# A change to a kernel

A Trainium2 kernel in raw Bass. Each change is traced through the code before it is run; then its result is given, and at the end why.

## The inputs

From the reference program:

~~~python
kernel_name = 'mk_adj_resnorm_d2_adj_r2_625ab3'
~~~

The reference program's inputs, by name, type and shape:

~~~text
x: float32 [8, 1024, 256]
adj: float32 [8, 1024, 1024]
L0_gnn_W1: float32 [512, 256]
L0_gnn_b1: float32 [512]
L0_gnn_gamma: float32 [512]
L0_gnn_beta: float32 [512]
L0_gnn_W2: float32 [256, 512]
L0_gnn_b2: float32 [256]
L1_gnn_W: float32 [256, 512]
~~~

## The kernel

This version passes the check below. Parts that the changes do not touch are left out, as marked.

~~~python
from contextlib import ExitStack
import concourse.bass as bass
from concourse import mybir
F32 = mybir.dt.float32
F32R = mybir.dt.float32r
BF16 = mybir.dt.bfloat16
ALU = mybir.AluOpType
ACT = mybir.ActivationFunctionType
P = 128
NORM_EPS = 1e-5
DEG_EPS = 1e-6
TINY = 1.1754944e-38
PRODUCT_BANKS = {
    "S1": (0, 1, 2, 3, 4, 5, 7, 6),
    "S2": (2, 3, 4, 5),
    "P": (0, 6, 2, 0, 6, 4, 2, 0),
    "M": (1, 7, 3, 1, 7, 5, 3, 1),
    "Q": (6, 7, 4, 5, 6, 7, 4, 5),
    "S3": (0, 1, 2, 3, 4, 5, 0, 1),
    "S4": (2, 3, 4, 5, 0, 1, 2, 3),
    "V": (4, 0, 2, 4, 0, 2, 4, 0),
    "VM": (5, 1, 3, 5, 1, 3, 5, 1),
    "L": (2, 3, 4, 5, 0, 1, 2, 3),
}
SPLIT = 4096.0
ROUND_DOWN = 1.0 - 0.5 / SPLIT
TRANSPOSE_BANKS = (6, 7)
N_BANKS = 8
Q_FIRST = 5
ROW_BANKS = (0, 1)
ROW_BEHIND = 0
T_SLOTS = 3
FIRST_DN_AT = (4, 6)
X1_SLOTS = 3
H_EARLY = 5
X1_IN_H = 6
DN_IN_Q = {5: (0,), 6: (1,)}
DN_BEFORE = {4: (4,), 5: (5,), 7: (6,)}
def graph_net(nc, x, adj, W1, b1, gamma, beta, W2, b2, WL, out):
    B, C, D = x.shape
    DH = W1.shape[0]
    NT = C // P
    ND = D // P
    NH = DH // P
    CH = 512
    NCH = C // CH
    assert NCH == 2 and NT == 8 and ND == 2 and NH == 4
    Q = 32
    NB = P // Q
    RB = C // NB
    assert RB == Q * NT
    DP = D + 2
    YP = 2 * D + 1
    NJ = NCH * NH
    NSQ = NCH * (NH - 1)
    BETWEEN = {1: ("gamma",), NT - 3: ("W1", "W1"), NT - 2: ("W2", "W2"), NT - 1: ("WL", "WL")}
    N_SIDE = TRANSPOSE_BANKS[0]
    set_of = {}
    def add_set(name, part):
        tb = TRANSPOSE_BANKS[0 if name == "bW2" else len(set_of) % 2]
        set_of[name, part] = tb, sum(other == tb for other, _ in set_of.values())
# ... lines 62 to 71 left out
    IN_B = 16 * NB
# ... lines 73 to 76 left out
    def add_job(stage, tile):
        if stage in PRODUCT_BANKS:
            bank = PRODUCT_BANKS[stage][tile]
        else:
            bank = TRANSPOSE_BANKS[turn[0] % 2]
            turn[0] += 1
        bank_of[stage, tile] = bank
        nth[stage, tile] = fills[bank]
        fills[bank] += 1
    for e in range(NT):
        add_job("S1", e)
    for j in range(NCH * ND):
        add_job("S2", j)
# ... lines 90 to 94 left out
    for stage in ("S3", "S4"):
        for e in range(NT):
            add_job(stage, e)
    for i in range(NT + 1):
        if i < NT:
            add_job("TX", i)
        if i > 0:
            add_job("V", i - 1)
            add_job("VM", i - 1)
    for i in range(NT):
        add_job("L", i)
    ctx = ExitStack()
    with ctx:
        at = [(nc.sbuf_base + 63) // 64 * 64]
        def place(name, shape, dt, offset=None):
            n = 4 if dt != BF16 else 2
            for d in shape[1:]:
                n *= d
            if offset is None:
                offset = at[0]
                at[0] += (n + 63) // 64 * 64
            return nc.alloc_sbuf_tensor_at(name, shape, dt, offset=offset), offset, offset + (n + 63) // 64 * 64
        raw, raw_at, _ = place("raw", [P, NT, C], F32)
        H, H_at, _ = place("H", [P, NT, C], F32R)
        adjT, _, _ = place("adjT", [P, NT, C], F32)
        HT, HT_at, _ = place("HT", [P, NT, C], F32R)
        x_hi, _, _ = place("x_hi", [P, NT, DP], F32R)
        x_lo, x_lo_at, _ = place("x_lo", [P, NT, D], F32R)
        m_hi, m_hi_at, _ = place("m_hi", [P, NT, D], F32R)
        m_lo, m_lo_at, _ = place("m_lo", [P, NT, D], F32R)
        x_in, _, _ = place("x_in", [P, NT, D], F32)
        xres, xres_at, _ = place("xres", [P, NT, D], F32)
        w_row, _, _ = place("w_row", [P, C], F32)
        W1_high, _, _ = place("W1_high", [P, ND, DH], F32R)
        W1_low, _, _ = place("W1_low", [P, ND, DH], F32R)
        W1_cross, _, _ = place("W1_cross", [P, ND, DH], F32R)
        gW2T, _, _ = place("gW2T", [P, NH, D + 1], F32)
        WLT, _, _ = place("WLT", [P, ND, 2 * D], F32)
        ssum_0, _, _ = place("ssum_0", [P, CH], F32)
        b2_row, _, _ = place("b2_row", [P, D], F32)
        bW2_row, _, _ = place("bW2_row", [P, D], F32)
        q_f32, q_at, _ = place("q_f32", [P, 2, D], F32)
        ident, _, _ = place("ident", [P, P], F32)
        small, _, _ = place("small", [P, 24, NT], F32)
        z_high, _, nxt = place("z_high", [P, ND, C], F32R, raw_at)
        z_f32, _, _ = place("z_f32", [P, ND, C], F32, nxt)
        z_low, _, nxt = place("z_low", [P, ND, C], F32R, nxt)
        z_cross, _, nxt = place("z_cross", [P, ND, C], F32R, nxt)
        hpre, hpre_at, nxt = place("hpre", [P, T_SLOTS, CH], F32, nxt)
        ssum_1, _, nxt = place("ssum_1", [P, CH], F32, nxt)
        ssum = (ssum_0, ssum_1)
        hT, _, _ = place("hT", [P, NH, C], F32, m_hi_at)
        assert nxt <= raw_at + 4 * NT * C
        adjB, _, _ = place("adjB", [P, NT, NB, RB], F32, raw_at)
        diagonals, _, nxt = place("diagonals", [P, NT, P], F32, raw_at)
        ones, _, _ = place("ones", [P, P], F32, nxt)
        yv, _, nxt = place("yv", [P, NT, YP], F32, HT_at)
        o_f32, _, nxt = place("o_f32", [P, 2, D], F32, nxt)
        unread_Q, _, _ = place("unread_Q", [P, C], BF16, hpre_at + 4 * CH * (T_SLOTS - 1))
        unread, _, _ = place("unread", [P, C], BF16, q_at)
        WL_high, _, nxt = place("WL_high", [P, ND, 2 * D], F32R, x_lo_at)
        WL_low, _, nxt = place("WL_low", [P, ND, 2 * D], F32R, nxt)
        assert nxt <= x_lo_at + 4 * NT * D
        WL_cross = [x_hi[:, 2 * d:2 * d + 2, 0:D] for d in range(ND)]
        x1_high = [x_hi[:, 2 * ND + n, 0:D] for n in range(X1_SLOTS)]
        x1_low, _, nxt = place("x1_low", [P, X1_SLOTS, D], F32R, H_at + 4 * C * X1_IN_H)
        x1_cross, _, nxt = place("x1_cross", [P, X1_SLOTS, D], F32R, nxt)
        assert nxt <= H_at + 4 * C * NT and 2 * ND + X1_SLOTS <= NT
        W1n, _, nxt = place("W1n", [P, NH, D], F32, m_hi_at)
        W2n, _, nxt = place("W2n", [P, ND, DH], F32, nxt)
        WLn, _, nxt = place("WLn", [P, ND, 2 * D], F32, nxt)
        beta_row, _, nxt = place("beta_row", [P, DH], F32, nxt)
        bW2_wide, _, nxt = place("bW2_wide", [P, ND, P], F32, nxt)
        gamma_n, _, nxt = place("gamma_n", [P, P], F32, nxt)
        mean_n, _, nxt = place("mean_n", [P, P], F32, nxt)
        assert nxt <= m_lo_at + 4 * NT * D and m_lo_at == m_hi_at + 4 * NT * D
        W2_mean, W2_sum = ssum_0[:, 0:D], ssum_0[:, D:2 * D]
        W1T, _, _ = place("W1T", [P, ND, DH], F32, xres_at)
        def col(n):
            return small[:, n, :]
        (dn, dn_pos, dn_safe, dn_inv, rDn, be_safe, rBe, deg_safe, rdeg, std_h, rstd_h, std_1, rstd_1,
         std_o, rstd_o, gb, shift_1, shift_o) = (col(n) for n in (*range(16), 18, 19))
        gamma_c, b1_c, bW2_c, eps_c = gb[:, 0:NH], gb[:, NH:2 * NH], small[:, 20, 0:ND], small[:, 16, 0:1]
        zero_c = small[:, 23, 0:1]
        stats, _, _ = place("stats", [P, NT, 6], F32)
        mv, _, _ = place("mv", [P, 3, NT, 2], F32)
        assert NT >= 2 * NH and at[0] <= nc.sbuf_usable_end, (at[0], nc.sbuf_usable_end)
        psum = ctx.enter_context(nc.psum_tensor("bank", [P, N_BANKS, 512], F32))
        banks = [psum[:, n, :] for n in range(N_BANKS)]
        def sem(name):
            return ctx.enter_context(nc.semaphore(name))
        bank_full = [sem(f"bank_full{n}") for n in range(N_BANKS)]
        bank_empty = [sem(f"bank_empty{n}") for n in range(N_BANKS)]
        raw_loaded = [sem(f"raw_loaded{n}") for n in range(NT // 2)]
        adjB_loaded = [sem(f"adjB_loaded{n}") for n in range(NT)]
        first_rows_loaded = [sem(f"first_rows_loaded{n}") for n in range(NT)]
        first_x_loaded = [sem(f"first_x_loaded{n}") for n in range(NT // 2)]
        adjT_ready, first_x_hi = (sem(n) for n in ("adjT_ready", "first_x_hi"))
        x_loaded, w_loaded, W2_loaded, W1_loaded, WL_loaded, gamma_loaded, beta_loaded, bias_loaded, table_loaded = (
            sem(n) for n in ("x_loaded", "w_loaded", "W2_loaded", "W1_loaded", "WL_loaded",
                              "gamma_loaded", "beta_loaded", "bias_loaded",
                              "table_loaded"))
        row_stored, row_loaded = sem("row_stored"), sem("row_loaded")
        ones_set, diagonals_done, row_full = sem("ones_set"), sem("diagonals_done"), sem("row_full")
        first_row_done = sem("first_row_done")
        rDn_dram = nc.dram_tensor("rDn_row", [C], F32)
        ident_zero, ident_ready, zero_ready, eps_ready, ones_ready, x_split, x_hi_done, xb_part, xb_ready = (
            sem(n) for n in ("ident_zero", "ident_ready", "zero_ready", "eps_ready", "ones_ready", "x_split", "x_hi_done",
                             "xb_part", "xb_ready"))
        q_hi_done, q_split, y_ones = (sem(n) for n in ("q_hi_done", "q_split", "y_ones"))
        H_ready, HT_ready, dn_ready, rDn_part, rDn_ready = (
            sem(n) for n in ("H_ready", "HT_ready", "dn_ready", "rDn_part", "rDn_ready"))
        be_done, rBe_ready, m_hi_done = (sem(n) for n in ("be_done", "rBe_ready", "m_hi_done"))
        relu_done, squared, squares_summed, msq_done = (
            sem(n) for n in ("relu_done", "squared", "squares_summed", "msq_done"))
# ... lines 210 to 229 left out
        def bank(stage, tile):
            return banks[bank_of[stage, tile]]
        def full(stage, tile, b):
            n = bank_of[stage, tile]
            return bank_full[n], b * fills[n] + (setup_fills[n] + nth[stage, tile] + 1)
        def emptied(stage, tile, b):
            n = bank_of[stage, tile]
            return bank_empty[n], b * fills[n] + (setup_empties[n] + nth[stage, tile] + 1)
        def free(stage, tile, b):
            n = bank_of[stage, tile]
            return bank_empty[n], b * fills[n] + (setup_empties[n] + nth[stage, tile])
        def set_full(name, part):
            tb, turn = set_of[name, part]
            return bank_full[tb], turn + 1
        def set_empty(name, part):
            tb, turn = set_of[name, part]
            return bank_empty[tb], turn + 1
        def set_bank(name, part):
            return banks[set_of[name, part][0]]
        def fills_bank(ins, stage, tile):
            ins.then_inc(bank_full[bank_of[stage, tile]], 1)
        def empties_bank(ins, stage, tile):
            ins.then_inc(bank_empty[bank_of[stage, tile]], 1)
        def over_graphs(eng, graph):
            with eng.Fori(0, B - 1) as b:
                graph(b, True)
            graph(B - 1, False)
        def store_run(queue, t, a):
            n = a * RB + t * Q
            queue.dma_start(out[B - 1, n:n + Q, :], xres[a * Q:(a + 1) * Q, t, :]).then_inc(out_stored, 16)
        block = ctx.enter_context(nc.Block())
        @block.sync
        def _(sp):
            def load_graph(b):
                for j in range(NT // 2):
                    if j == 0:
                        sp.wait_ge(*full("M", NJ - 1, b - 1))
                    elif j == NT // 2 - 1:
                        sp.wait_ge(*full("Q", NT - 1, b - 1))
                        sp.wait_ge(dn_ready, b * NT + len(DN_IN_Q))
                    for a in range(NB):
                        sp.dma_start(raw[a * Q:(a + 1) * Q, 2 * j:2 * j + 2, :],
                                     adj[b, a * RB + 2 * j * Q:a * RB + (2 * j + 2) * Q, :]
                                     .rearrange("(t r) e -> r t e", r=Q)).then_inc(raw_loaded[j], 16)
            def load_first_rows(t):
                sp.dma_start(raw[:, t, :], adj[0, t * P:(t + 1) * P, :]).then_inc(first_rows_loaded[t], 16)
            def load_first_x(j):
                sp.dma_start(x_in[:, 2 * j:2 * j + 2, :],
                             x[0, 2 * j * P:(2 * j + 2) * P, :].rearrange("(t p) d -> p t d", p=P))\
                  .then_inc(first_x_loaded[j], 16)
            def load_adjB(b, t):
                rows = adj[b, :, :].rearrange("(k t r) e -> t r k e", k=NB, t=NT)
                for a in range(NB):
                    sp.dma_start(adjB[a * Q:(a + 1) * Q, t, :, :], rows[t, :, :, a * RB:(a + 1) * RB])\
                      .then_inc(adjB_loaded[t], 16)
            def load_x(b):
                for a in range(NB):
                    sp.dma_start(x_in[a * Q:(a + 1) * Q, :, :],
                                 x[b, a * RB:(a + 1) * RB, :].rearrange("(t r) d -> r t d", r=Q)).then_inc(x_loaded, 16)
            def load_w(b):
                sp.dma_start(w_row[:, :], adj[b, 0, :].partition_broadcast(P)).then_inc(w_loaded, 16)
# ... lines 291 to 342 left out
        def _(pool):
            nc.gpsimd.memset(ident[:, :], 0.0).then_inc(ident_zero, 1)
            nc.gpsimd.memset(x_hi[:, :, D:DP].bitcast(F32), 1.0).then_inc(ones_ready, 1)
            nc.gpsimd.memset(eps_c, NORM_EPS).then_inc(eps_ready, 1)
            nc.gpsimd.memset(zero_c, 0.0).then_inc(zero_ready, 1)
# ... lines 348 to 350 left out
            pool.wait_ge(ident_zero, 1)
            nc.gpsimd.affine_select(out=ident[:, :], in_=ident[:, :], compare_op=ALU.not_equal, fill=1.0,
                                    base=0, pattern=[[-1, P]], channel_multiplier=1).then_inc(ident_ready, 1)
            def split_x(b):
                pool.wait_ge(x_hi_done, b)
                for t in range(NT):
                    nc.gpsimd.tensor_tensor(x_lo[:, t, :], x_in[:, t, :], x_hi[:, t, 0:D].bitcast(F32), ALU.subtract)\
                      .then_inc(x_split, 1)
            pool.wait_ge(W2T_scaled, NH // 2)
            for part in range(NH // 2):
                pool.wait_ge(*set_empty("W2", part))
            for k in range(1, NH):
                if k > 1:
                    pool.wait_ge(W2_summed, k - 1)
                nc.gpsimd.tensor_tensor(W2_sum, gW2T[:, 0, 0:D] if k == 1 else W2_sum, gW2T[:, k, 0:D], ALU.add)\
                  .then_inc(W2_summed, 1)
            pool.wait_ge(W2_mean_done, 1)
# ... lines 368 to 370 left out
            def residual(b):
                for t in range(NT):
                    nc.gpsimd.tensor_tensor(xres[:, t, :], x_in[:, t, :], x_in[:, t, :], ALU.add).then_inc(xb_part, 1)
                add_b2(b)
            def add_b2(b):
                for t in range(NT):
                    pool.wait_ge(xb_part, b * NT + t + 1)
                    nc.gpsimd.tensor_tensor(xres[:, t, :], xres[:, t, :], b2_row[:, :], ALU.add).then_inc(xb_ready, 1)
            def shift_of(norm, which, rstd, shift, scaled, done, i, b):
                pool.wait_ge(rstd_done[norm], b * NT + i + 1)
                nc.gpsimd.tensor_tensor(shift[:, i:i + 1], mv[:, which, i, 0:1], rstd[:, i:i + 1], ALU.mult)                  .then_inc(scaled, 1)
                pool.wait_ge(scaled, b * NT + i + 1)
                nc.gpsimd.tensor_tensor(shift[:, i:i + 1], zero_c, shift[:, i:i + 1], ALU.subtract).then_inc(done, 1)
            def graph(b, more, first=False):
# ... lines 385 to 390 left out
                for j in range(NJ):
                    if j % NH > 0:
                        pool.wait_ge(squared, b * NJ + j + 1)
                        if j % NH > 1:
                            pool.wait_ge(squares_summed, b * NSQ + j // NH * (NH - 1) + j % NH - 1)
                        nc.gpsimd.tensor_tensor(ssum[j // NH][:, :], ssum[j // NH][:, :], hpre[:, j % T_SLOTS, :], ALU.add)\
                          .then_inc(squares_summed, 1)
                for i in range(NT):
                    pool.wait_ge(q_hi_done, b * NT + i + 1)
                    nc.gpsimd.tensor_tensor(x_lo[:, i, :], q_f32[:, i % 2, :], x_hi[:, i, 0:D].bitcast(F32),
                                            ALU.subtract).then_inc(q_split, 1)
                if first:
# ... lines 403 to 414 left out
                def take_x1_cross(i):
                    pool.wait_ge(*emptied("TX", i, b))
                    n = i % X1_SLOTS
                    nc.gpsimd.tensor_tensor(x1_cross[:, n, :], x1_high[n].bitcast(F32),
                                            x1_low[:, n, :].bitcast(F32), ALU.subtract).then_inc(x1_cross_done, 1)
# ... lines 420 to 437 left out
        def _(act):
# ... lines 439 to 444 left out
            def split_x_hi(b):
                act.wait_ge(x_loaded, b * IN_B)
                nc.scalar.activation(x_hi[:, :, 0:D], x_in[:, :, :], ACT.Copy).then_inc(x_hi_done, 1)
            def split_first_x_hi(j):
                act.wait_ge(first_x_loaded[j], 16)
                nc.scalar.activation(x_hi[:, 2 * j:2 * j + 2, 0:D], x_in[:, 2 * j:2 * j + 2, :], ACT.Copy)\
                  .then_inc(first_x_hi, 1)
            def take_weight(name, part, target):
                act.wait_ge(*set_full(name, part))
                nc.scalar.activation(target, set_bank(name, part)[:, :], ACT.Copy)\
                  .then_inc(bank_empty[set_of[name, part][0]], 1)
            def scale_W2(part):
                act.wait_ge(*set_empty("gamma", 0))
                act.wait_ge(*set_full("W2", part))
                k = 2 * part
                nc.scalar.activation(gW2T[:, k, 0:D], set_bank("W2", part)[:, 0:D], ACT.Copy,
                                     scale=gamma_c[:, k:k + 1]).then_inc(W2T_scaled, 1)
                nc.scalar.activation(gW2T[:, k + 1, 0:D], set_bank("W2", part)[:, D:2 * D], ACT.Copy,
                                     scale=gamma_c[:, k + 1:k + 2]).then_inc(bank_empty[set_of["W2", part][0]], 1)
            def take_m_hi(stage, e, b, n):
                act.wait_ge(*full(stage, e, b))
                act.wait_ge(rBe_ready, b * NT + (e + 1 if stage == "S1" else NT))
                nc.scalar.activation(m_hi[:, e, :], bank(stage, e)[:, 0:D], ACT.Identity, scale=rBe[:, e:e + 1])\
                  .then_inc(m_hi_done, 1)
            def root(norm, which, std, i, b):
                act.wait_ge(var_done[norm], b * NT + i + 1)
                nc.scalar.activation(std[:, i:i + 1], mv[:, which, i, 1:2], ACT.Sqrt, bias=eps_c)\
                  .then_inc(std_done[norm], 1)
            def take_adjT(c, half):
                act.wait_ge(*set_full("adj", (c, half)))
                nc.scalar.activation(adjT[:, half * 4:half * 4 + 4, c * P:(c + 1) * P],
                                     set_bank("adj", (c, half))[:, :].rearrange("p (k c) -> p k c", c=P), ACT.Copy)\
                  .then_inc(bank_empty[set_of["adj", (c, half)][0]], 1)
            def take_set(name, part):
                if name == "W1":
                    take_weight("W1", part, W1T[:, part, :])
                elif name == "WL":
                    take_weight("WL", part, WLT[:, part, :])
                elif name == "W2":
                    scale_W2(part)
                else:
                    act.wait_ge(*set_full("gamma", 0))
                    nc.scalar.activation(gb, set_bank("gamma", 0)[:, 0:2 * NH], ACT.Copy)\
                      .then_inc(bank_empty[set_of["gamma", 0][0]], 1)
# ... lines 489 to 498 left out
            for e in range(NT):
                take_m_hi("S1", e, 0, e)
                if e == N_SIDE - 1:
                    for d in range(ND):
# ... lines 503 to 512 left out
            def store_rDn(b):
                act.wait_ge(rDn_ready, b + 1)
                act.wait_ge(row_loaded, b * 16)
                act.dma_start(rDn_dram.rearrange("(t p) -> p t", p=P), rDn, allow_slow_non_contiguous=True).then_inc(row_stored, 16)
            def load_rDn_row(b):
                act.wait_ge(row_stored, b * 16)
                act.dma_start(w_row[:, :], rDn_dram[:].partition_broadcast(P)).then_inc(row_loaded, 16)
# ... lines 520 to 523 left out
            def graph(b, more):
                def take_z_high(ch, d):
                    cols = slice(ch * CH, (ch + 1) * CH)
                    act.wait_ge(*emptied("S2", ch * ND + d, b))
                    nc.scalar.activation(z_high[:, d, cols], z_f32[:, d, cols], ACT.Copy,
                                         scale=ROUND_DOWN).then_inc(z_high_done, 1)
                    nc.scalar.activation(z_cross[:, d, cols], z_f32[:, d, cols], ACT.Copy,
                                         scale=SPLIT * ROUND_DOWN).then_inc(z_high_scaled, 1)
                def add_b1(j):
                    act.wait_ge(*full("P", j, b))
                    if j >= T_SLOTS and (j - T_SLOTS) % NH > 0:
                        act.wait_ge(squares_summed, b * NSQ + (j - T_SLOTS) // NH * (NH - 1) + (j - T_SLOTS) % NH)
                    elif j >= T_SLOTS:
                        act.wait_ge(relu_done, b * NJ + j - T_SLOTS + 1)
                    empties_bank(nc.scalar.activation(hpre[:, j % T_SLOTS, :], bank("P", j)[:, :], ACT.Identity,
                                                      scale=1.0 + 1.0 / SPLIT, bias=b1_c[:, j % NH:j % NH + 1]), "P", j)
                def take_relu(j):
                    act.wait_ge(*emptied("M", j, b))
                    nc.scalar.activation(hT[:, j % NH, j // NH * CH:(j // NH + 1) * CH], hpre[:, j % T_SLOTS, :], ACT.Relu)\
                      .then_inc(relu_done, 1)
                def square_mean(i):
                    act.wait_ge(*full("Q", i, b))
                    nc.scalar.activation(mv[:, 0, i, 0:1], bank("Q", i)[:, D:D + 1], ACT.Square).then_inc(msq_done, 1)
                def take_x_hi(i):
                    act.wait_ge(*emptied("Q", i, b))
                    nc.scalar.activation(x_hi[:, i, 0:D], q_f32[:, i % 2, :], ACT.Copy).then_inc(q_hi_done, 1)
                act.wait_ge(HT_ready, b * NT + NT)
                act.wait_ge(dn_ready, b * NT + NT)
                for d in range(ND):
# ... lines 553 to 574 left out
                def centre_rows(norm, rstd, shift, done, i):
                    act.wait_ge(done, b * NT + i + 1)
                    nc.scalar.activation(xres[:, i, :], xres[:, i, :], ACT.Identity,
                                         scale=rstd[:, i:i + 1], bias=shift[:, i:i + 1]).then_inc(normed[norm], 1)
                def take_x1(i):
                    n = i % X1_SLOTS
                    act.wait_ge(*full("TX", i, b))
                    nc.scalar.activation(x1_high[n], bank("TX", i)[:, 0:D], ACT.Copy, scale=ROUND_DOWN)\
                      .then_inc(x1_high_done, 1)
                    nc.scalar.activation(x1_cross[:, n, :], bank("TX", i)[:, 0:D], ACT.Copy, scale=SPLIT * ROUND_DOWN)\
                      .then_inc(x1_scaled, 1)
# ... lines 586 to 591 left out
                for i in range(NT):
# ... lines 593 to 596 left out
                    if i == 1:
                        centre_rows("1", rstd_1, shift_1, shift_1_done, NT - 1)
                    act.wait_ge(*full("V", i, b))
                    empties_bank(nc.scalar.activation(yv[:, i, 0:2 * D], bank("V", i)[:, :], ACT.Copy,
                                                      scale=1.0 + 1.0 / SPLIT), "V", i)
                if more:
                    act.wait_ge(*full("VM", NT - 1, b))
                    split_x_hi(b + 1)
                    load_rDn_row(b + 1)
# ... lines 606 to 619 left out
                if more:
                    for e in range(NT):
                        take_m_hi("S1", e, b + 1, e)
            over_graphs(act, graph)
        @block.vector
        def _(dve):
            def build_first_H(c):
                dve.wait_ge(first_rows_loaded[c], 16)
                nc.vector.tensor_scalar(H[:, c, :], raw[:, c, :], 0.0, None, ALU.not_equal).then_inc(H_ready, 1)
            def build_H_tile(c, b):
                dve.wait_ge(raw_loaded[c // 2], b * IN_B)
                nc.vector.tensor_scalar(H[:, c, :].rearrange("p (t k r) -> p t k r", t=NT, k=NB),
                                        raw[:, c, :].rearrange("p (k t r) -> p t k r", k=NB, t=NT), 0.0, None,
                                        ALU.not_equal).then_inc(H_ready, 1)
            def sum_Dn(c, b, into, loaded):
                dve.wait_ge(*loaded)
                if c == 0:
                    dve.wait_ge(w_loaded, b * 16 + 16)
                else:
                    dve.wait_ge(dn_ready, b * NT + c)
                nc.vector.scalar_tensor_tensor(out=into[:, :], in0=raw[:, c, :], scalar=0.0, in1=w_row[:, :],
                                               op0=ALU.not_equal, op1=ALU.mult,
                                               accum_out=dn[:, c:c + 1]).then_inc(dn_ready, 1)
            def build_rDn(b):
                dve.wait_ge(dn_ready, b * NT + NT)
                nc.vector.tensor_scalar(dn_pos, dn, 0.0, None, ALU.is_gt).then_inc(rDn_part, 1)
                nc.vector.tensor_scalar(dn_safe, dn, TINY, None, ALU.max).then_inc(rDn_part, 1)
                dve.wait_ge(rDn_part, b * 3 + 2)
                nc.vector.reciprocal(dn_inv, dn_safe).then_inc(rDn_part, 1)
                dve.wait_ge(rDn_part, b * 3 + 3)
                nc.vector.tensor_tensor(rDn, dn_inv, dn_pos, ALU.mult).then_inc(rDn_ready, 1)
            def inverse_root(norm, std, rstd, i, b):
                dve.wait_ge(std_done[norm], b * NT + i + 1)
                nc.vector.reciprocal(rstd[:, i:i + 1], std[:, i:i + 1]).then_inc(rstd_done[norm], 1)
            def centre(norm, which, rows, rstd, i, b):
                dve.wait_ge(rstd_done[norm], b * NT + i + 1)
                nc.vector.tensor_scalar(rows, rows, mv[:, which, i, 0:1], rstd[:, i:i + 1],
                                        ALU.subtract, ALU.mult).then_inc(normed[norm], 1)
            def moments(norm, which, src, i, b):
                nc.vector.bn_stats(stats[:, i, :], src)
                dve.drain()
                nc.vector.bn_aggr(mv[:, which, i, :], stats[:, i, :]).then_inc(var_done[norm], 1)
            def take_m_lo(stage, e, b, n):
                dve.wait_ge(m_hi_done, b * (2 * NT) + (n + 1))
                empties_bank(nc.vector.scalar_tensor_tensor(
                    out=m_lo[:, e, :], in0=bank(stage, e)[:, 0:D], scalar=rBe[:, e:e + 1],
                    in1=m_hi[:, e, :].bitcast(F32), op0=ALU.mult, op1=ALU.subtract), stage, e)
            def build_HT_columns(c):
                for half in range(2):
                    dve.wait_ge(*set_empty("adj", (c, half)))
                nc.vector.tensor_scalar(HT[:, :, c * P:(c + 1) * P], adjT[:, :, c * P:(c + 1) * P], 0.0, None,
                                        ALU.not_equal).then_inc(HT_ready, 1)
            def transpose_blocks(t, b):
                dve.wait_ge(adjB_loaded[t], (b - 1) * (16 * NB) + 16 * NB)
                nc.vector.transpose(adjT[:, :, t * P:(t + 1) * P],
                                    adjB[:, t, :, :].rearrange("p k (j c) -> p j k c", c=Q)).then_inc(adjT_ready, 1)
            def build_HT_rows(k, b):
                dve.wait_ge(adjT_ready, (b - 1) * NT + NT)
                nc.vector.tensor_scalar(HT[:, k, :], adjT[:, k, :], 0.0, None, ALU.not_equal).then_inc(HT_ready, 1)
            for n in range(N_SIDE):
                nc.vector.memset(banks[n][:, 0:1], 0.0).then_inc(bank_empty[n], 1)
            def sum_bW2():
                dve.wait_ge(W2_loaded, 16)
                dve.wait_ge(beta_loaded, 16)
                dve.wait_ge(dn_ready, 3)
                for o in range(ND):
                    if o > 0:
                        dve.wait_ge(bW2_summed, o)
                    nc.vector.scalar_tensor_tensor(out=unread[:, 0:DH], in0=W2n[:, o, :], scalar=1.0,
                                                   in1=beta_row[:, :], op0=ALU.mult, op1=ALU.mult,
                                                   accum_out=bW2_c[:, o:o + 1]).then_inc(bW2_summed, 1)
                for o in range(ND):
                    dve.wait_ge(bW2_summed, o + 1)
                    nc.vector.tensor_copy(bW2_wide[:, o, :], bW2_c[:, o:o + 1].to_broadcast([P, P]))\
                      .then_inc(bW2_wide_done, 1)
            def take_rBe(e, b):
                dve.wait_ge(*full("S1", e, b))
                nc.vector.tensor_scalar(be_safe[:, e:e + 1], bank("S1", e)[:, D:D + 1], 1.0, None, ALU.max)\
                  .then_inc(be_done, 1)
                dve.wait_ge(be_done, b * NT + e + 1)
                nc.vector.reciprocal(rBe[:, e:e + 1], be_safe[:, e:e + 1]).then_inc(rBe_ready, 1)
            def take_first_rBe():
                for e in range(N_SIDE):
                    dve.wait_ge(*full("S1", e, 0))
                nc.vector.tensor_scalar(be_safe[:, 0:N_SIDE], psum[:, 0:N_SIDE, D:D + 1].rearrange("p e c -> p (e c)"),
                                        1.0, None, ALU.max).then_inc(be_done, N_SIDE)
                dve.wait_ge(be_done, N_SIDE)
                nc.vector.reciprocal(rBe[:, 0:N_SIDE], be_safe[:, 0:N_SIDE]).then_inc(rBe_ready, N_SIDE)
            def take_W1_low(d):
                dve.wait_ge(W1_high_done, d + 1)
                nc.vector.tensor_tensor(W1_low[:, d, :], W1T[:, d, :], W1_high[:, d, :].bitcast(F32),
                                        ALU.subtract).then_inc(W1_low_done, 1)
            def take_W1_cross(d):
                dve.wait_ge(W1_low_done, d + 1)
                nc.vector.scalar_tensor_tensor(out=W1_cross[:, d, :], in0=W1_low[:, d, :].bitcast(F32), scalar=-SPLIT,
                                               in1=W1_high[:, d, :].bitcast(F32), op0=ALU.mult, op1=ALU.add)\
                  .then_inc(W1_cross_done, 1)
            def split_first_x_lo(tiles):
                for t in tiles:
                    nc.vector.tensor_tensor(x_lo[:, t, :], x_in[:, t, :], x_hi[:, t, 0:D].bitcast(F32), ALU.subtract)\
                      .then_inc(x_split, 1)
            for c in range(NT):
                build_first_H(c)
                if c % 2 == 0:
                    dve.wait_ge(first_x_hi, c // 2 + 1)
                    split_first_x_lo((c, c + 1))
                if c >= 2:
                    build_HT_columns(c - 2)
                if c in FIRST_DN_AT:
                    sum_Dn(FIRST_DN_AT.index(c), 0, unread, (first_rows_loaded[FIRST_DN_AT.index(c)], 16))
            sum_Dn(2, 0, unread, (first_rows_loaded[2], 16))
            sum_bW2()
            for t in (3, 4):
                sum_Dn(t, 0, unread, (first_rows_loaded[t], 16))
            take_first_rBe()
            take_m_lo("S1", 0, 0, 0)
            build_HT_columns(NT - 2)
            take_m_lo("S1", 1, 0, 1)
            build_HT_columns(NT - 1)
            for e in range(2, N_SIDE):
                take_m_lo("S1", e, 0, e)
            sum_Dn(5, 0, unread, (first_rows_loaded[5], 16))
            for e in range(N_SIDE, NT):
                take_rBe(e, 0)
                sum_Dn(e, 0, unread, (first_rows_loaded[e], 16))
                take_m_lo("S1", e, 0, e)
            build_rDn(0)
            nc.vector.memset(ones[:, :], 1.0).then_inc(ones_set, 1)
            dve.wait_ge(rDn_ready, 1)
            dve.wait_ge(ident_ready, 1)
            nc.vector.tensor_tensor(diagonals[:, :, :], ident[:, :].unsqueeze(1).to_broadcast([P, NT, P]),
                                    rDn.unsqueeze(2).to_broadcast([P, NT, P]), ALU.mult).then_inc(diagonals_done, 1)
            for d in range(ND):
                take_W1_low(d)
            for d in range(ND):
                take_W1_cross(d)
            def graph(b, more):
                dve.wait_ge(rDn_ready, b + 1)
                def scale_z(ch, d):
                    cols = slice(ch * CH, (ch + 1) * CH)
                    dve.wait_ge(*full("S2", ch * ND + d, b))
                    dve.wait_ge(row_loaded, b * 16 + 16)
                    if ch > 0:
                        dve.wait_ge(first_row_done, 1)
                    empties_bank(nc.vector.tensor_tensor(z_f32[:, d, cols], bank("S2", ch * ND + d)[:, :],
                                                         w_row[:, cols], ALU.mult), "S2", ch * ND + d)
                def take_z_low(ch, d):
                    cols = slice(ch * CH, (ch + 1) * CH)
                    dve.wait_ge(z_high_scaled, b * (NCH * ND) + ch * ND + d + 1)
                    nc.vector.scalar_tensor_tensor(
                        out=z_low[:, d, cols], in0=z_f32[:, d, cols], scalar=SPLIT,
                        in1=z_cross[:, d, cols].bitcast(F32), op0=ALU.mult, op1=ALU.subtract).then_inc(z_low_done, 1)
                def subtract_cross(j):
                    dve.wait_ge(*full("M", j, b))
                    dve.wait_ge(*emptied("P", j, b))
                    empties_bank(nc.vector.scalar_tensor_tensor(
                        out=hpre[:, j % T_SLOTS, :], in0=bank("M", j)[:, :], scalar=-1.0 / SPLIT,
                        in1=hpre[:, j % T_SLOTS, :], op0=ALU.mult, op1=ALU.add), "M", j)
                def square(j):
                    f, ch = j % NH, j // NH
                    h = hT[:, f, ch * CH:(ch + 1) * CH]
                    dve.wait_ge(relu_done, b * NJ + j + 1)
                    if j == 0:
                        dve.wait_ge(W2_centred, NH)
                    nc.vector.tensor_tensor(hpre[:, j % T_SLOTS, :] if f > 0 else ssum[ch][:, :], h, h, ALU.mult)\
                      .then_inc(squared, 1)
                def take_q(i):
                    dve.wait_ge(msq_done, b * NT + i + 1)
                    nc.vector.scalar_tensor_tensor(out=mv[:, 0, i, 1:2], in0=bank("Q", i)[:, D + 1:D + 2],
                                                   scalar=mv[:, 0, i, 0:1], in1=mv[:, 0, i, 0:1],
                                                   op0=ALU.max, op1=ALU.subtract).then_inc(var_done["h"], 1)
                    inverse_root("h", std_h, rstd_h, i, b)
                    dve.wait_ge(rstd_done["h"], b * NT + i + 1)
                    if i >= 2:
                        dve.wait_ge(q_split, b * NT + i - 1)
                    empties_bank(nc.vector.scalar_tensor_tensor(
                        out=q_f32[:, i % 2, :], in0=bank("Q", i)[:, 0:D], scalar=rstd_h[:, i:i + 1],
                        in1=bW2_row[:, :], op0=ALU.mult, op1=ALU.add), "Q", i)
                for d in range(ND):
                    scale_z(0, d)
# ... lines 800 to 810 left out
                def next_Dn(tiles, into):
                    if more:
                        for c in tiles:
                            sum_Dn(c, b + 1, into, (raw_loaded[c // 2], (b + 1) * IN_B))
# ... lines 815 to 827 left out
                def take_x1_low(i):
                    n = i % X1_SLOTS
                    dve.wait_ge(x1_scaled, b * NT + i + 1)
                    empties_bank(nc.vector.scalar_tensor_tensor(
                        out=x1_low[:, n, :], in0=bank("TX", i)[:, 0:D], scalar=SPLIT,
                        in1=x1_cross[:, n, :].bitcast(F32), op0=ALU.mult, op1=ALU.subtract), "TX", i)
                dve.wait_ge(xb_ready, b * NT + NT)
                for i in range(NT + 1):
                    if i in (NT - 2, NT - 1):
                        take_x1_low(i - (NT - 2))
                    if i < NT:
                        dve.wait_ge(*full("S4", i, b))
                        empties_bank(nc.vector.scalar_tensor_tensor(
                            out=xres[:, i, :], in0=bank("S4", i)[:, 0:D], scalar=rDn[:, i:i + 1],
                            in1=xres[:, i, :], op0=ALU.mult, op1=ALU.add), "S4", i)
                    if i > 0:
                        inverse_root("1", std_1, rstd_1, i - 1, b)
# ... lines 845 to 858 left out
                for i in range(NT):
                    dve.wait_ge(*full("VM", i, b))
                    dve.wait_ge(*emptied("V", i, b))
                    empties_bank(nc.vector.tensor_tensor(yv[:, i, 0:2 * D], yv[:, i, 0:2 * D], bank("VM", i)[:, :],
# ... lines 863 to 868 left out
                for i in range(NT + 1):
                    if i < NT:
                        dve.wait_ge(*full("L", i, b))
                        nc.vector.tensor_scalar(deg_safe[:, i:i + 1], bank("L", i)[:, D:D + 1], DEG_EPS, None,
                                                ALU.max).then_inc(deg_done, 1)
                    if i > 0:
                        inverse_root("o", std_o, rstd_o, i - 1, b)
                    if i < NT:
                        dve.wait_ge(deg_done, b * NT + i + 1)
                        nc.vector.reciprocal(rdeg[:, i:i + 1], deg_safe[:, i:i + 1]).then_inc(rdeg_done, 1)
                    if not more and i > 0:
                        centre("o", 2, xres[:, i - 1, :], rstd_o, i - 1, b)
                    if i < NT:
                        dve.wait_ge(rdeg_done, b * NT + i + 1)
                        empties_bank(nc.vector.scalar_tensor_tensor(
                            out=o_f32[:, i % 2, :], in0=bank("L", i)[:, 0:D], scalar=rdeg[:, i:i + 1],
                            in1=yv[:, i, 0:D], op0=ALU.mult, op1=ALU.add), "L", i)
                        dve.wait_ge(*emptied("L", i, b))
                        nc.vector.scalar_tensor_tensor(out=xres[:, i, :], in0=o_f32[:, i % 2, :], scalar=0.0,
                                                       in1=xres[:, i, :], op0=ALU.max, op1=ALU.add)\
                          .then_inc(sum_done, 1)
                        dve.wait_ge(sum_done, b * NT + i + 1)
                        moments("o", 2, xres[:, i, :], i, b)
                        if more:
                            transpose_blocks(i, b + 1)
                if more:
                    for e in range(NT):
                        build_HT_rows(e, b + 1)
                        if e >= 1:
                            take_rBe(e - 1, b + 1)
                            take_m_lo("S1", e - 1, b + 1, e - 1)
                    take_rBe(NT - 1, b + 1)
                    take_m_lo("S1", NT - 1, b + 1, NT - 1)
            over_graphs(dve, graph)
        @block.tensor
        def _(pe):
            mm = nc.tensor.matmul
            pe.wait_ge(ident_ready, 1)
            def transpose_four(name, part, four):
                tb, turn = set_of[name, part]
                if turn > 0:
                    pe.wait_ge(bank_empty[tb], turn)
                for j, src in enumerate(four):
                    last = nc.tensor.transpose(banks[tb][:, j * P:(j + 1) * P], src, ident[:, :])
                last.then_inc(bank_full[tb], 1)
            def tiled(stage, b, n_cols, ready, parts, operands, group=2, behind_k=None, before_last=None):
                def one(i, k):
                    for part in range(parts):
                        lhsT, rhs = operands(k, i, part)
                        last = mm(bank(stage, i)[:, 0:n_cols], lhsT, rhs, start=(k == 0 and part == 0),
                                  stop=(k == NT - 1 and part == parts - 1))
                    if k == NT - 1:
                        fills_bank(last, stage, i)
                for k in range(NT):
                    ready(k)
                    for i in range(group):
                        if k == 0:
                            pe.wait_ge(*free(stage, i, b))
                        one(i, k)
                    if behind_k:
                        behind_k(k)
                for i in range(group, NT):
                    if i == NT - 2 and before_last:
                        before_last()
                    pe.wait_ge(*free(stage, i, b))
                    for k in range(NT):
                        one(i, k)
            def H_columns(c, e):
                return H[:, c, e * P:(e + 1) * P]
            def s1_step(e, c, b):
                lhsT = H_columns(c, e)
                hi = (bank("S1", e)[:, 0:DP], lhsT, x_hi[:, c, :])
                lo = (bank("S1", e)[:, 0:D], lhsT, x_lo[:, c, :])
                for n, args in enumerate((hi, lo) if c < NT - 1 else (lo, hi)):
                    last = mm(*args, start=(c == 0 and n == 0), stop=(c == NT - 1 and n == 1))
                if c == NT - 1:
                    fills_bank(last, "S1", e)
            def transpose_adj(c, half):
                transpose_four("adj", (c, half), [raw[:, c, k * P:(k + 1) * P] for k in range(4 * half, 4 * half + 4)])
            def transpose_set(name, part):
                if name == "W1":
                    pe.wait_ge(W1_loaded, 16)
                    transpose_four("W1", part, [W1n[:, h, part * P:(part + 1) * P] for h in range(NH)])
                elif name == "WL":
                    pe.wait_ge(WL_loaded, 16)
                    transpose_four("WL", part, [WLn[:, o, (side * ND + part) * P:(side * ND + part + 1) * P]
                                                for side in range(2) for o in range(ND)])
                elif name == "W2":
                    pe.wait_ge(W2_loaded, 16)
                    transpose_four("W2", part, [W2n[:, o, k * P:(k + 1) * P]
                                                for k in (2 * part, 2 * part + 1) for o in range(ND)])
                elif name == "gamma":
                    pe.wait_ge(gamma_loaded, 32)
                    tb, turn = set_of["gamma", 0]
                    pe.wait_ge(bank_empty[tb], turn)
                    nc.tensor.transpose(banks[tb][:, 0:2 * NH], gamma_n[0:2 * NH, :], ident[0:2 * NH, 0:2 * NH])\
                      .then_inc(bank_full[tb], 1)
                else:
                    pe.wait_ge(bW2_wide_done, ND)
                    pe.wait_ge(mean_ready, 1)
                    pe.wait_ge(W2_summed, NH - 1)
                    tb, turn = set_of["bW2", 0]
                    pe.wait_ge(bank_empty[tb], turn)
                    mm(banks[tb][:, D:2 * D], mean_n[:, :], W2_sum, start=True, stop=True)
                    for o in range(ND):
                        last = nc.tensor.transpose(banks[tb][:, o * P:(o + 1) * P], bW2_wide[:, o, :], ident[:, :])
                    last.then_inc(bank_full[tb], 1)
            pe.wait_ge(ones_ready, 1)
            for c in range(NT):
                pe.wait_ge(first_rows_loaded[c], 16)
                transpose_adj(c, 0)
                if c == 0:
                    transpose_adj(c, 1)
                pe.wait_ge(H_ready, c + 1)
                pe.wait_ge(x_split, c + 1)
                for e in range(N_SIDE):
                    if c == 0:
                        pe.wait_ge(*free("S1", e, 0))
                    if e == 2 and c in BETWEEN:
                        transpose_set(BETWEEN[c][0], 0)
                    if e == 3 and c > 0:
                        transpose_adj(c, 1)
                    if e == 5 and len(BETWEEN.get(c, ())) > 1:
                        transpose_set(BETWEEN[c][1], 1)
                    s1_step(e, c, 0)
            for e in range(N_SIDE, NT):
                pe.wait_ge(*free("S1", e, 0))
                for c in range(NT):
                    if e == N_SIDE and c == NT - 3:
                        transpose_set("bW2", 0)
                    s1_step(e, c, 0)
            def make_row():
                pe.wait_ge(ones_set, 1)
                pe.wait_ge(diagonals_done, 1)
                for ch in range(NCH):
                    pe.wait_ge(*emptied("S1", ROW_BANKS[ch], 0))
                    mm(banks[ROW_BANKS[ch]][:, :], ones[:, :], diagonals[:, ch * 4:ch * 4 + 4, :],
                       start=True, stop=True).then_inc(row_full, 1)
            def graph(b, more, first=False):
                def s2_step(ch, k):
                    for d in range(ND):
                        job = ch * ND + d
                        if k == 0:
                            pe.wait_ge(*free("S2", job, b))
                        for n, m in enumerate((m_hi, m_lo)):
                            last = mm(bank("S2", job)[:, :], m[:, k, d * P:(d + 1) * P],
                                      HT[:, k, ch * CH:(ch + 1) * CH], start=(k == 0 and n == 0),
                                      stop=(k == NT - 1 and n == 1))
                        if k == NT - 1:
                            fills_bank(last, "S2", job)
                for k in range(NT):
                    pe.wait_ge(HT_ready, b * NT + max(NT // NCH, k + 1))
                    pe.wait_ge(*emptied("S1", k, b))
                    s2_step(0, k)
                pe.wait_ge(HT_ready, b * NT + NT)
                for k in range(NT):
                    s2_step(1, k)
# ... lines 1026 to 1062 left out
                def last_of_Q(c):
                    if Q_FIRST + c < NT:
                        take_product_Q(Q_FIRST + c)
                def transpose_x1(i):
                    pe.wait_ge(*free("TX", i, b))
                    pe.wait_ge(normed["1"], b * NT + i + 1)
                    for d in range(ND):
                        last = nc.tensor.transpose(bank("TX", i)[:, d * P:(d + 1) * P],
                                                   xres[:, i, d * P:(d + 1) * P], ident[:, :])
                    fills_bank(last, "TX", i)
                tiled("S3", b, D, lambda c: pe.wait_ge(q_split, b * NT + c + 1), 2,
                      lambda c, e, part: (H_columns(c, e), (x_hi, x_lo)[part][:, c, 0:D]),
                      group=4, behind_k=last_of_Q)
                tiled("S4", b, D, lambda e: pe.wait_ge(*emptied("S3", e, b)), 2,
                      lambda e, i, part: (HT[:, e, i * P:(i + 1) * P], (m_hi, m_lo)[part][:, e, :]),
                      before_last=lambda: (transpose_x1(0), transpose_x1(1)))
                transpose_x1(2)
# ... lines 1080 to 1099 left out
                tiled("L", b, D + 1, lambda j: pe.wait_ge(*emptied("VM", j, b)), 1,
                      lambda j, i, part: (adjT[:, j, i * P:(i + 1) * P], yv[:, j, D:YP]), group=1)
                if more:
                    pe.wait_ge(x_split, (b + 1) * NT + NT)
                    for e in range(NT):
                        pe.wait_ge(*free("S1", e, b + 1))
                        for c in range(NT):
                            if e == 0:
                                pe.wait_ge(H_ready, (b + 1) * NT + c + 1)
                            s1_step(e, c, b + 1)
            graph(0, True, True)
            with pe.Fori(1, B - 1) as b:
                graph(b, True)
            graph(B - 1, False)
_INS = ['x', 'adj', 'L0_gnn_W1', 'L0_gnn_b1', 'L0_gnn_gamma', 'L0_gnn_beta', 'L0_gnn_W2', 'L0_gnn_b2', 'L1_gnn_W']
def kernel(**inputs):
# ... lines 1116 to 1121 left out
    for name in _INS:
        a = _np.ascontiguousarray(inputs[name])
        arrays[f"in_{name}_dram"] = a
        args.append(nc.dram_tensor(f"in_{name}_dram", a.shape, _mybir.dt.from_np(a.dtype), kind="ExternalInput").ap())
    shape = inputs['x'].shape
    args.append(nc.dram_tensor("out_0_dram", shape, _mybir.dt.from_np(_np.dtype('float32')),
# ... lines 1128 to 1132 left out
~~~

## The check

Each version is built for the chip and then run in the instruction-level simulator with its race detector on. The run must end, and the outputs must be finite and agree with the reference within bounds. A version can fail by a data race, a semaphore race, a deadlock, NaN or inf, wrong values, a read of memory that it has not written, or a refusal by the build. The simulator fills memory that was never written with NaN and refuses most reads of bytes that still belong to an earlier tile.

## Change 1, to the kernel above

~~~diff
--- before.py
+++ after.py
@@ -118,6 +118,7 @@
         H, H_at, _ = place("H", [P, NT, C], F32R)
         adjT, _, _ = place("adjT", [P, NT, C], F32)
         HT, HT_at, _ = place("HT", [P, NT, C], F32R)
+        HT_f32, _, _ = place("HT_f32", [P, NT, C], F32, HT_at)
         x_hi, _, _ = place("x_hi", [P, NT, DP], F32R)
         x_lo, x_lo_at, _ = place("x_lo", [P, NT, D], F32R)
         m_hi, m_hi_at, _ = place("m_hi", [P, NT, D], F32R)
@@ -176,6 +177,7 @@
          std_o, rstd_o, gb, shift_1, shift_o) = (col(n) for n in (*range(16), 18, 19))
         gamma_c, b1_c, bW2_c, eps_c = gb[:, 0:NH], gb[:, NH:2 * NH], small[:, 20, 0:ND], small[:, 16, 0:1]
         zero_c = small[:, 23, 0:1]
+        be_sum = col(21)
         stats, _, _ = place("stats", [P, NT, 6], F32)
         mv, _, _ = place("mv", [P, 3, NT, 2], F32)
         assert NT >= 2 * NH and at[0] <= nc.sbuf_usable_end, (at[0], nc.sbuf_usable_end)
@@ -675,7 +677,8 @@
                                     adjB[:, t, :, :].rearrange("p k (j c) -> p j k c", c=Q)).then_inc(adjT_ready, 1)
             def build_HT_rows(k, b):
                 dve.wait_ge(adjT_ready, (b - 1) * NT + NT)
-                nc.vector.tensor_scalar(HT[:, k, :], adjT[:, k, :], 0.0, None, ALU.not_equal).then_inc(HT_ready, 1)
+                nc.vector.tensor_scalar(HT_f32[:, k, :], adjT[:, k, :], 0.0, None, ALU.not_equal, ALU.add,
+                                        accum_out=be_sum[:, k:k + 1]).then_inc(HT_ready, 1)
             for n in range(N_SIDE):
                 nc.vector.memset(banks[n][:, 0:1], 0.0).then_inc(bank_empty[n], 1)
             def sum_bW2():
@@ -692,10 +695,8 @@
                     dve.wait_ge(bW2_summed, o + 1)
                     nc.vector.tensor_copy(bW2_wide[:, o, :], bW2_c[:, o:o + 1].to_broadcast([P, P]))\
                       .then_inc(bW2_wide_done, 1)
-            def take_rBe(e, b):
-                dve.wait_ge(*full("S1", e, b))
-                nc.vector.tensor_scalar(be_safe[:, e:e + 1], bank("S1", e)[:, D:D + 1], 1.0, None, ALU.max)\
-                  .then_inc(be_done, 1)
+            def take_rBe(e, b, count):
+                nc.vector.tensor_scalar(be_safe[:, e:e + 1], count, 1.0, None, ALU.max).then_inc(be_done, 1)
                 dve.wait_ge(be_done, b * NT + e + 1)
                 nc.vector.reciprocal(rBe[:, e:e + 1], be_safe[:, e:e + 1]).then_inc(rBe_ready, 1)
             def take_first_rBe():
@@ -740,7 +741,8 @@
                 take_m_lo("S1", e, 0, e)
             sum_Dn(5, 0, unread, (first_rows_loaded[5], 16))
             for e in range(N_SIDE, NT):
-                take_rBe(e, 0)
+                dve.wait_ge(*full("S1", e, 0))
+                take_rBe(e, 0, bank("S1", e)[:, D:D + 1])
                 sum_Dn(e, 0, unread, (first_rows_loaded[e], 16))
                 take_m_lo("S1", e, 0, e)
             build_rDn(0)
@@ -894,10 +896,10 @@
                 if more:
                     for e in range(NT):
                         build_HT_rows(e, b + 1)
+                        dve.wait_ge(HT_ready, b * NT + NT + e + 1)
+                        take_rBe(e, b + 1, be_sum[:, e:e + 1])
                         if e >= 1:
-                            take_rBe(e - 1, b + 1)
                             take_m_lo("S1", e - 1, b + 1, e - 1)
-                    take_rBe(NT - 1, b + 1)
                     take_m_lo("S1", NT - 1, b + 1, NT - 1)
             over_graphs(dve, graph)
         @block.tensor
@@ -935,9 +937,9 @@
                         one(i, k)
             def H_columns(c, e):
                 return H[:, c, e * P:(e + 1) * P]
-            def s1_step(e, c, b):
+            def s1_step(e, c, b, columns=D):
                 lhsT = H_columns(c, e)
-                hi = (bank("S1", e)[:, 0:DP], lhsT, x_hi[:, c, :])
+                hi = (bank("S1", e)[:, 0:columns], lhsT, x_hi[:, c, 0:columns])
                 lo = (bank("S1", e)[:, 0:D], lhsT, x_lo[:, c, :])
                 for n, args in enumerate((hi, lo) if c < NT - 1 else (lo, hi)):
                     last = mm(*args, start=(c == 0 and n == 0), stop=(c == NT - 1 and n == 1))
@@ -990,13 +992,13 @@
                         transpose_adj(c, 1)
                     if e == 5 and len(BETWEEN.get(c, ())) > 1:
                         transpose_set(BETWEEN[c][1], 1)
-                    s1_step(e, c, 0)
+                    s1_step(e, c, 0, DP)
             for e in range(N_SIDE, NT):
                 pe.wait_ge(*free("S1", e, 0))
                 for c in range(NT):
                     if e == N_SIDE and c == NT - 3:
                         transpose_set("bW2", 0)
-                    s1_step(e, c, 0)
+                    s1_step(e, c, 0, DP)
             def make_row():
                 pe.wait_ge(ones_set, 1)
                 pe.wait_ge(diagonals_done, 1)
~~~

### Trace

1. The hunks, in order.
- Adds `HT_f32`, `[P, NT, C]` F32, placed at `HT_at`: the same bytes as `HT` (F32R) under a second tensor name.
- Adds `be_sum = col(21)`, a `[128, 8]` fp32 slice of `small`.
- `build_HT_rows` writes `HT_f32[:, k, :]` instead of `HT[:, k, :]`, gains `ALU.add` as second op and `accum_out=be_sum[:, k:k + 1]`; it still increments `HT_ready`.
- `take_rBe` takes its input as `count` and loses `dve.wait_ge(*full("S1", e, b))`.
- The first-graph loop for e = 6, 7 restores that wait and passes `bank("S1", e)[:, D:D + 1]`.
- The end of DVE `graph`: after each `build_HT_rows(e, b + 1)`, a wait on `HT_ready`, then `take_rBe` from `be_sum`; the shifted and trailing `take_rBe` calls go.
- `s1_step` gains `columns=D`; the hi matmul's output and `x_hi` slice narrow to `columns`.
- The two first-graph calls pass `DP`.

2. Space and `be_sum`. `HT_f32` has an explicit offset, so `at[0]` does not move. `small` is `[P, 24, NT]`; the printed lines use columns 0 to 16, 18, 19, 20 and 23. Column 21 is in range and has no other printed user. `be_sum[:, e]` is written by `build_HT_rows(e, b + 1)` just before its read.

3. Is `be_sum` the number that the S1 column held? With D = 256, column D of `x_hi` was set to 1.0, so `bank("S1", e)[p, D]` was the sum over c and rows r of `H[r, c, e*P + p]`: the count of non-zero entries in the adjacency column that partition p of tile e stands for. `HT[:, k, :]` is the same 0/1 matrix transposed, with that column on partition p of tile k and 1024 nodes along the free dimension. Its row sum is the same count, at most 1024, exact in fp32. The layouts of `H` and `HT` must match on the edge index already, since S2 multiplies `m[:, k, ...]` with `HT[:, k, ...]` on shared partitions. The value holds if the accumulator reduces with the second op; the Trainium skill does not say how `tensor_scalar` picks it.

4. The new `HT_ready` wait. The first graph gives 8 increments from `build_HT_columns`. At the end of graph 0: e = 0 increments to 9, wait 0 + 8 + 0 + 1 = 9; e = 4 gives 13 against 13; e = 7 gives 16 against 16. At the end of graph 1: 17 to 24 against 8 + 8 + e + 1. Each wait is met by the build just issued, and only DVE increments this semaphore. The read of `be_sum[:, e]` is covered, provided the increment sits on the instruction that writes the accumulator, as `dn_ready` is used to cover `dn` in `sum_Dn`.

5. `be_done` and `rBe_ready`. After the first graph both are at 6 + 2 = 8. For b + 1 = 1, `take_rBe(e, 1, ...)` waits `be_done` at 8 + e + 1: 9 at e = 0, 16 at e = 7. There are 8 calls a graph, before and after. `take_m_hi("S1", e, b + 1, e)` waits `rBe_ready` at 8 + e + 1, matching.

6. Does the dropped `full("S1")` wait expose anything? DVE still reads the bank in `take_m_lo`, behind `m_hi_done`; `take_m_hi` increments that after `act.wait_ge(*full(stage, e, b))`. The bank read is ordered through ScalarE, and ScalarE's read has ended before DVE's starts. The write of `rBe[:, e]` now comes earlier. Its previous readers are the S3-stage `take_m_hi` and `take_m_lo` of graph b. Those calls are in lines left out. DVE has by then waited on `full("S4")` and `full("L")`, which PE reaches only after `emptied("S3", e, b)`, so the old reads are complete.

7. A cycle? DVE order for the next graph: build 0, rBe 0, build 1, rBe 1, `take_m_lo` 0. That last waits on ScalarE's `take_m_hi` 0, which needs `rBe_ready` 9 (given) and S1 tile 0 from PE, which needs `x_split`, `H_ready` and a free bank, none produced later on DVE's queue by this change. No cycle forms.

8. The narrowed matmul. For later graphs hi and lo both write columns 0:256; `start` is on c = 0, n = 0, which covers all 256. No printed reader of S1 column D remains for b ≥ 1. The first graph keeps 258 columns, and `take_first_rBe` reads column D of banks 0 to 5 as written.

9. Who writes `HT` under its own name? In the first graph `build_HT_columns` does. `yv` is also placed at `HT_at`: YP = 513, 8 × 513 × 4 = 16416 bytes, followed by `o_f32`, 2048 bytes from offset 16448 after rounding to 64 (16416 / 64 = 256.5, so 257 × 64). `HT` rows are 4096 bytes each, so `yv` covers rows 0 to 3 and the start of row 4, and `o_f32` ends at 18496, inside row 4. During graph 0 these bytes are rewritten as `yv` and `o_f32`. Before the change `build_HT_rows` wrote them back under the name `HT`. Now they are written under `HT_f32`, all eight rows, and no printed line writes `HT` again.

10. The first read. In graph 1, `s2_step(0, 0)` runs after `pe.wait_ge(HT_ready, b * NT + max(NT // NCH, k + 1))` = 12 and `emptied("S1", 0, 1)`. It reads `HT[:, 0, 0:512]`. The order against the DVE write is sound: 12 is build e = 3. The last writer of those bytes, however, is the tensor `HT_f32`, not `HT`. The simulator refuses most reads of bytes that belong to another tile, and every other alias in this kernel is written under its own name before it is read, with `.bitcast(F32)` used for a view in another dtype. This read occurs on every schedule once B ≥ 2.

11. The dtype. `HT` is F32R and feeds matmuls as the moving operand in S2 and the stationary operand in S4. Its other producers, like those of `H`, `x_lo` and `m_lo`, write an F32R output. The new producer writes F32 into the same bytes. Is that refused at build? The kernel has `nc.gpsimd.memset(x_hi[:, :, D:DP].bitcast(F32), 1.0)` feeding an F32R matmul, which builds, though that is a memset. The Trainium skill does not say whether the build checks the producer of an F32R operand, nor whether it follows a second name at the same address. The values 0.0 and 1.0 need no rounding. The point stays open, as does a refusal of `accum_out` with `scalar2` None; the output and accumulator are both fp32 in SBUF, which is legal for DVE.

12. Weighing. Semaphore counts, bank ordering and the value of the count close in steps 3 to 8. A refusal by the build would come first but rests on unstated behaviour. The printed lines show a certain event: from graph 1 on, PE reads `HT` whose bytes were last written as `HT_f32`. The forecast is that the simulator refuses the first S2 matmul of graph 1 as a read of another tile's bytes.

Verdict before the run: it reads memory that it has not written, or goes out of bounds (chance of passing: 22 in 100).

### Result

The version read memory that it had not written, or went out of bounds.

~~~text
RuntimeError: Attempt to read data for sbuf tensor HT_52 (id: 9) accessed memory that's potentially conflicting with
  - HT_f32_53 (line 116, 
~~~

## Trying a fix

Step 10 found it. The message's `HT_52` is the tensor that S2 reads, and `HT_f32_53` is the alias that `build_HT_rows` wrote at `HT_at`; the message is cut after line 116. A repair must write those bytes as `HT`, whose F32R dtype the old producer had.

~~~diff
--- before.py
+++ after.py
@@ -119,5 +119,4 @@
         adjT, _, _ = place("adjT", [P, NT, C], F32)
         HT, HT_at, _ = place("HT", [P, NT, C], F32R)
-        HT_f32, _, _ = place("HT_f32", [P, NT, C], F32, HT_at)
         x_hi, _, _ = place("x_hi", [P, NT, DP], F32R)
         x_lo, x_lo_at, _ = place("x_lo", [P, NT, D], F32R)
@@ -678,5 +677,5 @@
             def build_HT_rows(k, b):
                 dve.wait_ge(adjT_ready, (b - 1) * NT + NT)
-                nc.vector.tensor_scalar(HT_f32[:, k, :], adjT[:, k, :], 0.0, None, ALU.not_equal, ALU.add,
+                nc.vector.tensor_scalar(HT[:, k, :], adjT[:, k, :], 0.0, None, ALU.not_equal, ALU.add,
                                         accum_out=be_sum[:, k:k + 1]).then_inc(HT_ready, 1)
             for n in range(N_SIDE):
~~~

S2 and S4 then read bytes last written under `HT`, and the count still comes from `be_sum`. No semaphore count or offset changes. The new risk is a build refusal of `accum_out` beside an F32R output, which no printed line combines. A race or a wrong reduction in `be_sum` could also have been hidden, since the first run stopped before the new counts were fully used. The counts close by hand, so a pass is likelier. Chance of passing: 72 in 100.

The patched version passed the check.

The run confirms that writing `HT[:, k, :]` with `accum_out` builds and passes the check; the patched version was not run on a chip. The patch only quiets the check: the same values go to the same bytes in the same order, under the name that is read. It adds no wait and gives up no part of the change beyond the alias. No change in results is expected from it. The "must" in the try is too strict: the simulator's ownership check asks only that a reader name the tensor that last wrote the bytes, so the readers of `HT` and its first-graph writer `build_HT_columns` could instead have been moved to the alias, with a view in F32R for the writers and the matmuls alike. That was not run.

## Why change 1 failed

The deciding rule comes from the check's statement: the simulator refuses most reads of bytes that still belong to another tensor. The refusal does not name the instruction. It is likely the first `s2_step` of graph 1, `HT[:, k, ch * CH:(ch + 1) * CH]` with k = 0 and ch = 0. That read also stands in the passing kernel, where `build_HT_rows` wrote under the name that is read.

By the code only the checker objects. `HT_ready` orders write and read, and the passing kernel already feeds an F32R matmul with 1.0 written through `x_hi[:, :, D:DP].bitcast(F32)`. On a chip: not run.

The trace in hindsight. Steps 9 and 10 decided it.

Step 6 rested on the left-out S3 calls, step 7 on the left-out calls of `build_H_tile`, which raises `H_ready`, and the "every other alias" of step 10 on writers that are partly left out.

The first run settles step 11 as to the build, which accepted both the F32 alias and `accum_out` with `scalar2` None. The patched version keeps the accumulator and the `HT_ready` wait, and its pass settles the doubts of steps 3 and 4 in the simulator alone. It writes F32R, so it does not have the dtype mismatch of step 11.

To carry over. When a change places a second tensor at an existing tensor's offset and moves a write to it, check that each later reader names the tensor that last wrote those bytes; correct semaphore order does not satisfy the simulator's ownership check.
